# A change to a kernel

A Trainium2 kernel in raw Bass. Each change is traced through the code before it is run; then its result is given, and at the end why.

## The inputs

From the reference program:

~~~python
kernel_name = 'mk_sandwich_d1_jaxref_r8_631e5f'
~~~

The reference program's inputs, by name, type and shape:

~~~text
L0_attn_x: float32 [4, 512, 256]
L0_attn_Wq1: float32 [256, 128]
L0_attn_Wq2: float32 [128, 512]
L0_attn_Wk1: float32 [256, 128]
L0_attn_Wk2: float32 [128, 512]
L0_attn_Wv: float32 [256, 512]
L0_attn_Wo: float32 [512, 256]
L0_attn_norm_w: float32 [512]
L0_ffn_W1: float32 [6, 1024, 256]
L0_ffn_B1: float32 [6, 1024]
L0_ffn_W2: float32 [6, 256, 1024]
L0_ffn_B2: float32 [6, 256]
L0_ffn_LN_G: float32 [5, 256]
L0_ffn_LN_B: float32 [5, 256]
~~~

## The kernel

This version passes the check below.

~~~python
import numpy as np
import concourse.bass as bass
from concourse import mybir
from contextlib import ExitStack
NT = 4
NB = 6
TOK = 512
TAIL = 2
LAG = 3
RING = 4
EARLY = 2
XR = 4
HR = 4
SR = 2
EPS_LN = 1e-5
EPS_RMS = 1e-6
A_AT = [0.0, 20.4, 55.5, 91.9]
A_LONG = [22.0, 31.5, 43.7, 43.1]
F_AT = 50.01
W_AT = 10.46
F_MIX = 5.97
F_STEP = 2.62
LASTS = {"sync": 0.1, "scalar": 0.55, "vector": 0.6, "gpsimd": 1.2, "tensor": 1.29,
         "_st": 0.34, "_mv": 0.08, "_nm": 0.33, "_rs": 0.96, "_ve": 0.17, "ri": 0.96, "a": 0.34,
         "ms": 0.07, "pev": 0.4, "turn": 0.86, "zk": 0.65, "zq": 0.65, "rms": 0.8, "q": 4.7,
         "mulg": 0.69, "addb": 0.69, "addb2": 0.69, "x1": 0.69, "wp_hi": 0.95, "wp_lo": 1.2, "wv_lo": 2.3,
         "wo_lo": 2.3, "wo_scaled": 1.9, "fin0": 0.34, "fin1": 0.69}
HOP = 0.21
LAND = 2.1
RATE = 3e5
def arrange(queues, ring_free, slot_free, moved):
    todo = {e: sorted(q, key=lambda o: (o[0], o[1])) for e, q in queues.items()}
    order = {e: [] for e in queues}
    clock = {e: 0.0 for e in queues}
    ends, issued = {}, set()
    banks, bank_of, prior = [None] * (RING + EARLY), {}, {}
    shut = set()
    slots, slot_of = [None] * XR, {}
    wire = 0.0
    def lasts(e, done):
        if done is None:
            return LASTS[e] if e != "gpsimd" else 0.69
        return LASTS.get(done[0], LASTS.get(done[0][-3:], LASTS[e]))
    def free(places, freed_by, but=()):
        found = None
        for i, who in enumerate(places):
            if i in but:
                continue
            if who is None:
                at = 0.0
            elif freed_by[who] in ends:
                at = ends[freed_by[who]] + HOP
            else:
                continue
            if found is None or at < found[0]:
                found = (at, i)
        return found
    def start(e, o):
        t = clock[e]
        for w in o[2]:
            if w[0] == "after":
                if w[1] not in issued:
                    return None
            elif w[0] == "ring":
                f = free(banks, ring_free, shut)
                if f is None:
                    return None
                t = max(t, f[0])
                if w[1][0] == "turn" and w[1][1:3] not in slot_of:
                    f = free(slots, slot_free)
                    if f is None:
                        return None
            elif w[0] == "slot":
                if w[1:] not in slot_of:
                    return None
            elif w[0] == "claim":
                f = free(banks[w[1]:w[1] + 1], ring_free)
                if f is None:
                    return None
                t = max(t, f[0])
            elif w in ends:
                t = max(t, ends[w] + HOP)
            else:
                return None
        return t
    while any(todo.values()):
        best = None
        for e, q in todo.items():
            pick = None
            for o in (q[:1] if e == "sync" else q[:160]):
                t = start(e, o)
                if t is None:
                    continue
                rank = (max(t, clock[e] + 0.05), o[0], o[1])
                if pick is None or rank < pick[0]:
                    pick = (rank, t, o)
            if pick and (best is None or pick[1] < best[1]):
                best = (e, *pick[1:])
        assert best, [(e, q[0][0], q[0][4]) for e, q in todo.items() if q]
        e, t, o = best
        done = o[4]
        for w in o[2]:
            if w[0] == "ring":
                i = free(banks, ring_free, shut)[1]
                prior["ring", done] = banks[i] and ring_free[banks[i]]
                banks[i] = done
                bank_of[done] = i
                if done[0] == "turn" and done[1:3] not in slot_of:
                    i = free(slots, slot_free)[1]
                    prior["slot", *done[1:3]] = slots[i] and slot_free[slots[i]]
                    slots[i] = done[1:3]
                    slot_of[done[1:3]] = i
            elif w[0] == "claim":
                prior[w] = banks[w[1]] and ring_free[banks[w[1]]]
                shut.add(w[1])
        clock[e] = t + (0.1 if done in moved else lasts(e, done))
        if done:
            issued.add(done)
            ends[done] = clock[e]
            if done in moved:
                wire = max(wire, clock[e]) + moved[done] / RATE
                ends[done] = wire + LAND
        todo[e].remove(o)
        order[e].append(o)
    return order, bank_of, slot_of, prior
def f_key(g):
    return F_AT + F_MIX * min(g, 16) + F_STEP * max(g - 16, 0)
def sandwich(nc, x, wq1, wk1, wq2, wk2, wv, wo, nw, w1, b1, w2, b2, lng, lnb, ident_in, out):
    f32 = mybir.dt.float32
    f32r = mybir.dt.float32r
    ALU = mybir.AluOpType
    ACT = mybir.ActivationFunctionType
    ctx = ExitStack()
    with ctx:
        def sb(name, shape, dt=f32):
            return ctx.enter_context(nc.sbuf_tensor(name, shape, dt))
        X = sb("X", [128, NT, 4, 256])
        R = sb("R", [128, NT, 4, 256])
        XH = sb("XH", [128, XR, 2, TOK], f32r)
        XL = sb("XL", [128, XR, 2, TOK], f32r)
        WH = sb("WH", [128, 2, 4096], f32r)
        WL = sb("WL", [128, 2, 4096], f32r)
        STG = sb("STG", [128, SR, 1024])
        HF = sb("HF", [128, 3, TOK])
        HH = sb("HH", [128, HR, TOK], f32r)
        HL = sb("HL", [128, HR, TOK], f32r)
        GB = sb("GB", [128, 2, 3, 256])
        B20 = GB[:, 1, 2, :]
        FB = sb("FB", [128, TOK])
        AB = sb("AB", [128, 2, TOK])
        KB = sb("KB", [128, 2, TOK])
        QB = sb("QB", [128, 4, TOK])
        SB = sb("SB", [128, 4, TOK])
        UH = sb("UH", [128, 2, TOK], f32r)
        UL = sb("UL", [128, 2, TOK], f32r)
        OH = sb("OH", [128, 2, TOK], f32r)
        OL = sb("OL", [128, 2, TOK], f32r)
        B1 = sb("B1", [128, NB * 8])
        NW = sb("NW", [128, 4])
        ID = sb("ID", [128, 128])
        ONE = sb("ONE", [128, 1])
        WARM = sb("WARM", [128, 1])
        QU = sb("QU", [128, 1])
        MH = sb("MH", [128, 4])
        ST = sb("ST", [128, NT, 4, 6])
        MV = sb("MV", [128, NT, 4, 2])
        VE = sb("VE", [128, NT, 4])
        RS = sb("RS", [128, NT, 4])
        MS = sb("MS", [128, NT, 4])
        RI = sb("RI", [128, NT, 4])
        BK = [ctx.enter_context(nc.psum_tensor(f"BK{i}", [128, TOK], f32)) for i in range(8)]
        PA = [BK[6], BK[7]]
        ACC = [[BK[4], BK[5]], [BK[6], BK[7]]]
        queues = {e: [] for e in ("sync", "scalar", "vector", "gpsimd", "tensor")}
        sems, place = {}, {}
        ring_free, slot_free = {}, {}
        bank_of, slot_of, moved = {}, {}, {}
        def op(engine, key, waits, emit, done=None, step=1):
            queues[engine].append((key, len(queues[engine]), waits, emit, done, step))
        def product(key, waits, emit, done, freed):
            ring_free[done] = freed
            op("tensor", key, [*waits, ("ring", done)], lambda e: emit(e, bank_of[done]), done)
        def load(key, dst, src, name, waits=(), engine="sync"):
            moved[name] = 4 * int(np.prod(dst.shape))
            op(engine, key, waits, lambda e: e.dma_start(dst, src), name, 16)
        AW = {"q1": 0, "k1": 256, "q2": 512, "k2": 1024, "v": 1536, "o": 2560}
        raw = {"q1": R[:, 3, 0, :], "k1": R[:, 3, 1, :],
               "q2": R[:, 3, 2:4, :].rearrange("p a n -> p (a n)"),
               "k2": R[:, 2, 0:2, :].rearrange("p a n -> p (a n)"),
               "v": R[:, 1, :, :].rearrange("p a n -> p (a n)"),
               "o": STG[:, 0, :]}
        size = {"q1": 256, "k1": 256, "q2": 512, "k2": 512, "v": 1024, "o": 1024}
        srcs = {"q1": wq1, "k1": wk1, "q2": wq2, "k2": wk2, "v": wv, "o": wo}
        for c in range(4):
            load(-100 + c, X[:, 0, c, :], x[0][:, c, :], (f"ldx0{c}",),
                 engine="sync" if c % 2 == 0 else "scalar")
        for w, key in (("q1", -97), ("k1", -96), ("q2", -93), ("k2", -92), ("v", -91)):
            load(key, raw[w], srcs[w], ("ldw_" + w,), engine="scalar" if w in ("q1", "k1") else "sync")
        load(-95, ID[:, :], ident_in, ("ldid",))
        for t in range(1, NT):
            load(-80 + t, X[:, t, :, :], x[t], (f"ldx{t}",))
        load(-85, NW[:, :], nw, ("ldnw",))
        load(-84, raw["o"], srcs["o"], ("ldw_o",))
        load(-70, B1[:, :], b1, ("ldb1",))
        load(-69, B20, b2[0:1, :].to_broadcast([128, 256]), ("ldb2",))
        op("vector", -100, [], lambda e: e.memset(ONE[:, :], 1.0), ("one",))
        op("gpsimd", -100, [], lambda e: e.memset(MH[:, :], -0.5), ("mhalf",))
        op("gpsimd", -99, [], lambda e: e.memset(QU[:, :], 0.25), ("quarter",))
        op("scalar", -98, [("one",)], lambda e: e.activation(WARM[:, :], ONE[:, :], ACT.Silu), ("warm",))
        def split(key, src, hi, lo, name, ready, hi_waits=(), lo_waits=(), lo_engine="gpsimd"):
            op("scalar", key, [*ready, *hi_waits],
               lambda e: e.activation(hi, src, ACT.Copy), (name + "_hi",))
            op(lo_engine, key + 0.5, [(name + "_hi",), *ready, *lo_waits],
               lambda e: e.tensor_tensor(lo, src, hi.bitcast(f32), ALU.subtract), (name + "_lo",))
        for w, key in (("q1", -60), ("k1", -59), ("q2", -12.6), ("k2", -12.4), ("v", -12.2)):
            a = AW[w]
            split(key, raw[w], WH[:, 1, a:a + size[w]], WL[:, 1, a:a + size[w]], "w" + w,
                  [("ldw_" + w,)], lo_engine="vector" if w in ("q1", "k1") else "gpsimd")
        op("gpsimd", -2, [("ldw_o",), ("ldnw",)],
           lambda e: e.tensor_tensor(STG[:, 0, :].rearrange("p (m n) -> p m n", m=4),
                                     STG[:, 0, :].rearrange("p (m n) -> p m n", m=4),
                                     NW[:, :].unsqueeze(2).to_broadcast([128, 4, 256]), ALU.mult),
           ("wo_scaled",))
        split(0.5, raw["o"], WH[:, 1, 2560:3584], WL[:, 1, 2560:3584], "wo", [("wo_scaled",)])
        def piece(p):
            b, i = (p - 1) // 4, (p - 1) % 4
            src = (w1 if i < 2 else w2)[b][:, (i % 2) * 1024:(i % 2) * 1024 + 1024]
            return b, i, src, 1024 * i
        for p in range(1, 1 + 4 * NB):
            b, i, src, a = piece(p)
            if b == 0:
                key = W_AT + 9.0 * i
            else:
                key = f_key(32 * (b - 1)) + 12.0 + 14.0 * i
                if b == 1:
                    key = A_AT[3] + A_LONG[3] + 8.0 + 12.0 * i
            slot = p % SR
            freed = []
            if p >= SR:
                prev = p - SR
                freed = [("wo_lo",)] if prev == 0 else [("wp_lo", prev, 0), ("wp_lo", prev, 1)]
            load(key - 12 if b else -60 + i, STG[:, slot, :], src, (f"ldp{slot}", p), freed)
            if b == 0:
                free = []
            elif b == 1:
                free = [("proj", NT - 1, 3)]
            else:
                free = [("mm2", 4 * (b - 2) + 3, 7)]
            hi, lo = WH[:, b % 2, a:a + 1024], WL[:, b % 2, a:a + 1024]
            op("scalar", key, [(f"ldp{slot}", p), *free],
               lambda e, hi=hi, slot=slot: e.activation(hi, STG[:, slot, :], ACT.Copy), ("wp_hi", p))
            for h in range(2):
                part = slice(512 * h, 512 * h + 512)
                op("gpsimd", key + 1.5 + 2 * h, [("wp_hi", p), (f"ldp{slot}", p), *free],
                   lambda e, hi=hi, lo=lo, slot=slot, part=part: e.tensor_tensor(
                       lo[:, part], STG[:, slot, part], hi[:, part].bitcast(f32), ALU.subtract),
                   ("wp_lo", p, h))
        for b in range(NB - 1):
            key = -10.0 if b == 0 else f_key(24) if b == 1 else f_key(32 * (b - 1)) + 20
            free = [("addb2", 4 * b - 1)] if b else []
            for i, v in enumerate((lng[b:b + 1, :], lnb[b:b + 1, :], b2[b + 1:b + 2, :])):
                load(key + 0.01 * i, GB[:, b % 2, i, :], v.to_broadcast([128, 256]), (f"ldg{b % 2}", b, i), free)
        def stats(key, name, t, src, ready, gap=0.0):
            for c in range(4):
                op("vector", key + gap * c, [w for w in ready(c)],
                   lambda e, c=c: e.bn_stats(ST[:, t, c, :], src[:, c, :]), (name + "_st", t, c))
            for c in range(4):
                op("vector", key + gap * 4 + 0.01 * c, [(name + "_st", t, c)],
                   lambda e, c=c: e.bn_aggr(MV[:, t, c, :], ST[:, t, c, :]), (name + "_mv", t, c))
            op("gpsimd", key + gap * 4 + 0.5, [(name + "_mv", t, 3)],
               lambda e: e.tensor_scalar(VE[:, t, :], MV[:, t, :, 1], EPS_LN, 1.0, ALU.add, ALU.mult),
               (name + "_ve", t))
            op("gpsimd", key + gap * 4 + 0.6, [(name + "_ve", t), ("mhalf",)],
               lambda e: e.tensor_tensor(RS[:, t, :], VE[:, t, :], MH[:, :], ALU.pow),
               (name + "_rs", t))
        def norm(key, name, t, dst, src, gap=0.0, extra=()):
            for c in range(4):
                op("vector", key + gap * c, [(name + "_rs", t), *extra],
                   lambda e, c=c: e.tensor_scalar(dst[:, c, :], src[:, c, :], MV[:, t, c, 0:1],
                                                  RS[:, t, c:c + 1], ALU.subtract, ALU.mult),
                   (name + "_nm", t, c))
        def turn(key, name, t, ready, last_use, gap=1.2):
            slot_free[name, t] = last_use
            for k in range(2):
                def tr(e, bank, k=k):
                    for c in range(4):
                        m = e.transpose(bank[:, c * 128:(c + 1) * 128], R[:, t, c, k * 128:(k + 1) * 128], ID[:, :])
                    return m
                ev = ("turn", name, t, k)
                product(key + gap * k, [*ready, ("ldid",)], tr, ev, ("xlo", name, t, k))
                op("scalar", key + gap * k + 0.8, [ev, ("slot", name, t)],
                   lambda e, k=k, ev=ev: e.activation(XH[:, slot_of[name, t], k, :], bank_of[ev][:, :], ACT.Copy),
                   ("xhi", name, t, k))
                op("vector", key + gap * k + 1.5, [("xhi", name, t, k), ("slot", name, t)],
                   lambda e, k=k, ev=ev: e.tensor_tensor(XL[:, slot_of[name, t], k, :], bank_of[ev][:, :],
                                                         XH[:, slot_of[name, t], k, :].bitcast(f32), ALU.subtract),
                   ("xlo", name, t, k))
        def xt(name, t, k):
            return XH[:, slot_of[name, t], k, :], XL[:, slot_of[name, t], k, :]
        def mm3(e, dst, pairs, first=True, last=True, fresh=None):
            todo = []
            for (sh, sl), (mh, ml) in pairs:
                todo += [(sl, mh), (sh, ml), (sh, mh)]
            for i, (s, m) in enumerate(todo):
                r = e.matmul(dst, s, m, start=first and i == 0, stop=last and i == len(todo) - 1)
            return r
        def w_att(name, a, n):
            a += AW[name]
            return WH[:, 1, a:a + n], WL[:, 1, a:a + n]
        for t in range(NT):
            A, LONG = A_AT[t], A_LONG[t]
            x_in = (lambda c: [(f"ldx0{c}",)]) if t == 0 else (lambda c, t=t: [(f"ldx{t}",)])
            stats(A - 16, "l1", t, X[:, t], x_in, 0.5)
            raw_done = {0: [], 1: [("wv_lo",)], 2: [("wk2_lo",)], 3: [("wq1_lo",), ("wk1_lo",), ("wq2_lo",)]}[t]
            norm(A - 11, "l1", t, R[:, t], X[:, t], 0.5, raw_done)
            turn(A - 7.5, "l1", t, [("l1_nm", t, 3)], ("v", t, 3))
            for q in range(2):
                w = ("q1", "k1")[q]
                ev = ("u", t, q)
                def up(e, bank, w=w, t=t):
                    return mm3(e, bank[:, :], [(w_att(w, 128 * k, 128), xt("l1", t, k)) for k in range(2)])
                product(A - 3 + q, [("xlo", "l1", t, 1), (f"w{w}_lo",)], up, ev, ("ulo", t, q))
                ufree = [] if t < 1 else [("zq" if q == 0 else "zk", t - 1, 3)]
                op("scalar", A - 2 + q, [ev, *ufree],
                   lambda e, q=q, ev=ev: e.activation(UH[:, q, :], bank_of[ev][:, :], ACT.Copy), ("uhi", t, q))
                op("vector", A - 1.4 + q, [("uhi", t, q), *ufree],
                   lambda e, q=q, ev=ev: e.tensor_tensor(UL[:, q, :], bank_of[ev][:, :],
                                                         UH[:, q, :].bitcast(f32), ALU.subtract), ("ulo", t, q))
            for m in range(4):
                ev = ("zq", t, m)
                product(A + 0.8 * m, [("ulo", t, 0), ("wq2_lo",)] + ([("after", ("v", t - 1, 3))] if t else []),
                        lambda e, bank, m=m: mm3(e, bank[:, :], [(w_att("q2", 128 * m, 128), (UH[:, 0, :], UL[:, 0, :]))]),
                        ev, ("zc", t, m))
                used = [(n, t - 1, m) for n in ("osq", "ohi", "olo")] if t else []
                op("vector", A + 0.9 + 0.8 * m, [ev, *used],
                   lambda e, m=m, ev=ev: e.tensor_copy(QB[:, m, :], bank_of[ev][:, :]), ("zc", t, m))
            def silu(e):
                for m in range(4):
                    r = e.activation(QB[:, m, :], QB[:, m, :], ACT.Silu)
                return r
            op("scalar", A + 4.5, [("zc", t, m) for m in range(4)], silu, ("q", t))
            for m in range(4):
                M = A + 2.0 + (LONG - 2) / 4 * m
                i = 4 * t + m
                p = i % 2
                def before(name, d=2, i=i):
                    return [(name, (i - d) // 4, (i - d) % 4)] if i >= d else []
                zk, v = ("zk", t, m), ("v", t, m)
                product(M, [("ulo", t, 1), ("wk2_lo",)],
                        lambda e, bank, m=m: mm3(e, bank[:, :], [(w_att("k2", 128 * m, 128), (UH[:, 1, :], UL[:, 1, :]))]),
                        zk, ("t1", t, m))
                product(M + 1.0, [("xlo", "l1", t, 1), ("wv_lo",), ("after", zk)],
                        lambda e, bank, m=m, t=t: mm3(e, bank[:, :], [(w_att("v", 512 * k + 128 * m, 128), xt("l1", t, k))
                                                                      for k in range(2)]),
                        v, ("kv", t, m))
                ab, kb, qb, hb = AB[:, p, :], KB[:, p, :], QB[:, m, :], SB[:, m, :]
                op("scalar", M + 1.0, [zk, *before("t2", 1)],
                   lambda e, zk=zk: e.activation(FB[:, :], bank_of[zk][:, :], ACT.Tanh, scale=0.5), ("t1", t, m))
                op("scalar", M + 1.7, [("t1", t, m), ("quarter",), *before("scan")],
                   lambda e, kb=kb: e.activation(kb, FB[:, :], ACT.Tanh, scale=0.25, bias=QU[:, :]), ("t2", t, m))
                op("vector", M + 2.4, [("t2", t, m), *before("scan")],
                   lambda e, ab=ab, kb=kb: e.tensor_scalar(ab, kb, 0.5, 0.5, ALU.mult, ALU.add), ("a", t, m))
                op("vector", M + 3.3, [v, ("a", t, m)],
                   lambda e, kb=kb, v=v: e.scalar_tensor_tensor(kb, kb, -1.0, bank_of[v][:, :], ALU.add, ALU.mult),
                   ("kv", t, m))
                op("vector", M + 4.8, [("kv", t, m), ("a", t, m)] + ([("rms", t - 1)] if t else []),
                   lambda e, ab=ab, kb=kb, hb=hb: e.tensor_tensor_scan(hb, ab, kb, 0.0, ALU.mult, ALU.add),
                   ("scan", t, m))
                op("gpsimd", M + 6.0, [("scan", t, m), ("q", t)],
                   lambda e, qb=qb, hb=hb: e.tensor_tensor(qb, qb, hb, ALU.mult), ("o", t, m))
                op("scalar", M + 7.4, [("o", t, m), *before("proj")],
                   lambda e, qb=qb, p=p: e.activation(OH[:, p, :], qb, ACT.Copy), ("ohi", t, m))
                op("scalar", M + 8.0, [("o", t, m)],
                   lambda e, qb=qb, hb=hb: e.activation(hb, qb, ACT.Square), ("osq", t, m))
                op("vector", M + 8.1, [("o", t, m), ("ohi", t, m), *before("proj")],
                   lambda e, qb=qb, p=p: e.tensor_tensor(OL[:, p, :], qb, OH[:, p, :].bitcast(f32), ALU.subtract),
                   ("olo", t, m))
                def proj(e, p=p, m=m):
                    wh, wl = w_att("o", 256 * m, 256)
                    for c in range(4):
                        oh, ol = (h[:, p, c * 128:(c + 1) * 128] for h in (OH, OL))
                        dst = PA[c // 2][:, (c % 2) * 256:(c % 2) * 256 + 256]
                        for i, (s, w) in enumerate(((ol, wh), (oh, wl), (oh, wh))):
                            r = e.matmul(dst, s, w, start=(m == 0 and c % 2 == 0 and i == 0),
                                         stop=(m == 3 and i == 2), skip_group_check=True)
                    return r
                op("tensor", M + 8.8, [("olo", t, m), ("ohi", t, m), ("wo_lo",)]
                   + ([("after", ("proj", t, m - 1))] if m else [("pev", t - 1, 3)] if t else []), proj, ("proj", t, m))
            for m in range(1, 4):
                op("gpsimd", A + 2.0 + (LONG - 2) / 4 * m + 8.6,
                   [("osq", t, m), ("osq", t, 0) if m == 1 else ("ssum", t, m - 1)],
                   lambda e, m=m: e.tensor_tensor(SB[:, 0, :], SB[:, 0, :], SB[:, m, :], ALU.add), ("ssum", t, m))
            def rms(e, bank):
                for c in range(4):
                    r = e.matmul(bank[:, c:c + 1], SB[:, 0, c * 128:(c + 1) * 128], ONE[:, :],
                                 start=(c == 0), stop=True, skip_group_check=True)
                return r
            Z = M + 9.5
            product(Z, [("ssum", t, 3), ("one",)], rms, ("rms", t), ("ms", t))
            op("vector", Z + 0.3, [("rms", t)],
               lambda e, t=t: e.tensor_scalar(MS[:, t, :], bank_of["rms", t][:, 0:4], 0.25 / 512, EPS_RMS,
                                              ALU.mult, ALU.add), ("ms", t))
            op("gpsimd", Z + 0.5, [("ms", t), ("mhalf",)],
               lambda e, t=t: e.tensor_tensor(RI[:, t, :], MS[:, t, :], MH[:, :], ALU.pow), ("ri", t))
            for c in range(4):
                op("vector", Z + 1.6 + 0.3 * c, [("ri", t), *(("proj", t, m) for m in range(4)), ("turn", "l1", t, 1)],
                   lambda e, t=t, c=c: e.tensor_scalar(R[:, t, c, :], PA[c // 2][:, (c % 2) * 256:(c % 2) * 256 + 256],
                                                       RI[:, t, c:c + 1], -0.5, ALU.mult, ALU.mult), ("pev", t, c))
            stats(Z + 3, "l2", t, R[:, t], lambda c, t=t: [("pev", t, c)], 0.4)
            norm(Z + 6.5, "l2", t, R[:, t], R[:, t], 0.3)
            for c in range(4):
                op("gpsimd", Z + 7.5 + 0.6 * c, [("l2_nm", t, c)],
                   lambda e, t=t, c=c: e.tensor_tensor(X[:, t, c, :], X[:, t, c, :], R[:, t, c, :], ALU.add),
                   ("x1", t, c))
            stats(Z + 9, "l3", t, X[:, t], lambda c, t=t: [("x1", t, c)], 0.4)
            norm(Z + 13.5, "l3", t, R[:, t], X[:, t], 0.3)
            turn(Z + 15, "l3", t, [("l3_nm", t, 3)], ("mm1", t, 7))
            for c in range(4):
                op("gpsimd", Z + 17.5 + 0.01 * c, [("turn", "l3", t, 1)],
                   lambda e, t=t, c=c: e.tensor_tensor(R[:, t, c, :], R[:, t, c, :], B20, ALU.add),
                   ("addb2", t) if c == 3 else None)
        for n in range(4 * NB):
            b, t = n // 4, n % 4
            src = "l3" if b == 0 else f"f{b - 1}"
            acc = 0 if n < 2 else (n + 1) % 2
            for j in range(8):
                g = 8 * n + j
                K = f_key(g)
                def at(name, d, g=g):
                    return [(name, (g - d) // 8, (g - d) % 8)] if g >= d else []
                ev = ("mm1", n, j)
                if j == 0:
                    steps2 = []
                def mm1(e, bank, b=b, t=t, j=j, src=src):
                    return mm3(e, bank[:, :], [((WH[:, b % 2, 1024 * k + 128 * j:1024 * k + 128 * j + 128],
                                                 WL[:, b % 2, 1024 * k + 128 * j:1024 * k + 128 * j + 128]),
                                                xt(src, t, k)) for k in range(2)])
                product(K, [("xlo", src, t, 1), *(("wp_lo", 1 + 4 * b + i, h) for i in range(2) for h in range(2))], mm1, ev, ("ghi", n, j))
                hf, hs = g % 3, g % HR
                bias = B1[:, 8 * b + j:8 * b + j + 1]
                op("scalar", K + 1.5, [("mm1", n, j), *at("hlo", 3), ("ldb1",)],
                   lambda e, ev=ev, hf=hf, bias=bias: e.activation(HF[:, hf, :], bank_of[ev][:, :], ACT.Gelu, bias=bias),
                   ("gf", n, j))
                op("scalar", K + 2.2, [("mm1", n, j), *at("mm2", HR)],
                   lambda e, ev=ev, hs=hs, bias=bias: e.activation(HH[:, hs, :], bank_of[ev][:, :], ACT.Gelu, bias=bias),
                   ("ghi", n, j))
                op("vector", K + 2.9, [("gf", n, j), ("ghi", n, j), *at("mm2", HR)],
                   lambda e, hf=hf, hs=hs: e.tensor_tensor(HL[:, hs, :], HF[:, hf, :], HH[:, hs, :].bitcast(f32),
                                                           ALU.subtract), ("hlo", n, j))
                def mm2(e, b=b, n=n, j=j, hs=hs, acc=acc, chunks=range(4)):
                    a = 2048 + 256 * j
                    wh, wl = WH[:, b % 2, a:a + 256], WL[:, b % 2, a:a + 256]
                    for c in chunks:
                        oh, ol = (h[:, hs, c * 128:(c + 1) * 128] for h in (HH, HL))
                        dst = ACC[acc][c // 2][:, (c % 2) * 256:(c % 2) * 256 + 256]
                        for i, (s, w) in enumerate(((ol, wh), (oh, wl), (oh, wh))):
                            r = e.matmul(dst, s, w, start=(j == 0 and c % 2 == 0 and i == 0),
                                         stop=(j == 7 and i == 2), skip_group_check=True)
                    return r
                steps2.append(mm2)
                free = [("after", ("mm2", n, j - 1))]
                if j == 0:
                    free = ([("claim", RING + i) for i in range(EARLY)] if n == 0 else [("y", 0, 1)] if n == 1 else
                            [("pev", NT - 1, 3)] if n == 2 else [("y", 1, 1)] if n == 3 else [("y", n - 2, 1)])
                if n == 4 * NB - 1 and j >= 8 - TAIL:
                    continue
                op("tensor", f_key(g + LAG) + 1.3, [("hlo", n, j), ("ghi", n, j), *(("wp_lo", 3 + 4 * b + i, h) for i in range(2) for h in range(2)), *free],
                   mm2, ("mm2", n, j))
            E = f_key(8 * n + 7 + LAG) + 3.0
            if n == 4 * NB - 1:
                for h in range(2):
                    def both(e, h=h):
                        for f in steps2[8 - TAIL:]:
                            r = f(e, chunks=(2 * h, 2 * h + 1))
                        return r
                    op("tensor", E - 2 + h, [*(x for j in range(8 - TAIL, 8) for x in (("hlo", n, j), ("ghi", n, j))),
                                             ("after", ("mm2", n, 7 - TAIL))], both, ("end", h))
            for h in range(2):
                op("vector", E + 0.7 * h, [("end", h) if n == 4 * NB - 1 else ("mm2", n, 7), ("addb2", n)],
                   lambda e, n=n, t=t, h=h, acc=acc: e.tensor_tensor(
                       R[:, t, 2 * h:2 * h + 2, :].rearrange("p a n -> p (a n)"), ACC[acc][h][:, :],
                       R[:, t, 2 * h:2 * h + 2, :].rearrange("p a n -> p (a n)"), ALU.add), ("y", n, h))
            name = f"f{b}"
            sp = 1.0 if n < 4 * NB - 4 else 0.3 if n < 4 * NB - 1 else 0.0
            stats(E + 1.5 * sp, name, t, R[:, t], lambda c, n=n: [("y", n, c // 2)], 1.3 * sp)
            norm(E + 9 * sp, name, t, R[:, t], R[:, t], 1.3 * sp)
            if b < NB - 1:
                for i, (nm, o) in enumerate((("mulg", ALU.mult), ("addb", ALU.add))):
                    for c in range(4):
                        wait = ([("ldg%d" % (b % 2), b, 2), (name + "_nm", t, c)] if i == 0 else [("mulg", n, c)])
                        op("gpsimd", E + 14 + 3 * i + 0.5 * c, wait,
                           lambda e, t=t, c=c, b=b, i=i, o=o: e.tensor_tensor(R[:, t, c, :], R[:, t, c, :],
                                                                              GB[:, b % 2, i, :], o), (nm, n, c))
                turn(E + 20, name, t, [("addb", n, 3)], ("mm1", n + 4, 7), 2.6)
                for c in range(4):
                    op("gpsimd", E + 24 + 0.5 * c, [("turn", name, t, 1)],
                       lambda e, t=t, c=c, b=b: e.tensor_tensor(R[:, t, c, :], R[:, t, c, :],
                                                                GB[:, b % 2, 2, :], ALU.add),
                       ("addb2", n + 4) if c == 3 else None)
            else:
                for c in range(4):
                    eng = "gpsimd" if c % 2 else "vector"
                    op(eng, E + 5 + 0.01 * c, [(name + "_nm", t, c)],
                       lambda e, t=t, c=c: e.tensor_tensor(R[:, t, c, :], R[:, t, c, :], X[:, t, c, :], ALU.add),
                       (f"fin{c % 2}", t, c))
                    load(E + 6 + 0.01 * c, out[t][:, c, :], R[:, t, c, :], ("stored", t, c), [(f"fin{c % 2}", t, c)])
        op("sync", 1e9, [("stored", NT - 1, 3)], lambda e: None)
        order, banks, slots, prior = arrange(queues, ring_free, slot_free, moved)
        bank_of.update((d, BK[i]) for d, i in banks.items())
        slot_of.update(slots)
        owner = {}
        for e, q in order.items():
            for key, _, waits, emit, done, step in q:
                if done is None:
                    continue
                s = done[0]
                if s not in sems:
                    sems[s] = [ctx.enter_context(nc.semaphore("s_" + s)), 0]
                    owner[s] = e
                assert owner[s] == e, s
                sems[s][1] += step
                place[done] = sems[s][1]
        def resolve(w):
            return prior[w] if w[0] in ("ring", "slot", "claim") else None if w[0] == "after" else w
        def issue(eng, name):
            seen = {}
            for key, _, waits, emit, done, step in order[name]:
                for w in waits:
                    w = resolve(w)
                    if w is None:
                        continue
                    s, v = w[0], place[w]
                    if seen.get(s, 0) < v:
                        seen[s] = v
                        eng.wait_ge(sems[s][0], v)
                last = emit(eng)
                if done is not None:
                    last.then_inc(sems[done[0]][0], step)
        block = ctx.enter_context(nc.Block())
        @block.sync
        def _(eng):
            issue(eng, "sync")
        @block.scalar
        def _(eng):
            issue(eng, "scalar")
        @block.vector
        def _(eng):
            issue(eng, "vector")
        @block.gpsimd
        def _(eng):
            issue(eng, "gpsimd")
        @block.tensor
        def _(eng):
            issue(eng, "tensor")
def kernel(**inputs):
    import concourse.bacc as bacc
    from concourse.bass_utils import run_bass_kernel_spmd
    a = {k[3:]: np.asarray(v) for k, v in inputs.items()}
    feat = {
        "x": a["attn_x"].reshape(4, 4, 128, 256).transpose(0, 2, 1, 3),
        "wq1": a["attn_Wq1"].reshape(2, 128, 128).transpose(1, 0, 2).reshape(128, 256),
        "wk1": a["attn_Wk1"].reshape(2, 128, 128).transpose(1, 0, 2).reshape(128, 256),
        "wq2": a["attn_Wq2"],
        "wk2": a["attn_Wk2"],
        "wv": a["attn_Wv"].reshape(2, 128, 512).transpose(1, 0, 2).reshape(128, 1024),
        "wo": a["attn_Wo"].reshape(4, 128, 256).transpose(1, 0, 2).reshape(128, 1024),
        "nw": a["attn_norm_w"].reshape(4, 128).T,
        "w1": a["ffn_W1"].transpose(0, 2, 1).reshape(6, 2, 128, 1024).transpose(0, 2, 1, 3).reshape(6, 128, 2048),
        "b1": a["ffn_B1"].reshape(6, 8, 128).transpose(2, 0, 1).reshape(128, 48),
        "w2": a["ffn_W2"].transpose(0, 2, 1).reshape(6, 8, 128, 256).transpose(0, 2, 1, 3).reshape(6, 128, 2048),
        "b2": a["ffn_B2"],
        "lng": a["ffn_LN_G"],
        "lnb": a["ffn_LN_B"],
        "ident": np.eye(128, dtype=np.float32),
    }
    nc = bacc.Bacc("TRN2", target_bir_lowering=False, num_devices=1)
    arrays, args = {}, []
    for name, v in feat.items():
        v = np.ascontiguousarray(v)
        arrays[f"in_{name}"] = v
        args.append(nc.dram_tensor(f"in_{name}", v.shape, mybir.dt.from_np(v.dtype), kind="ExternalInput").ap())
    out = nc.dram_tensor("out_0", (4, 128, 4, 256), mybir.dt.float32, kind="ExternalOutput").ap()
    sandwich(nc, *args, out)
    r = run_bass_kernel_spmd(nc, [arrays], core_ids=[0])
    got = np.asarray(r.results[0]["out_0"])
    return got.transpose(0, 2, 1, 3).reshape(4, 512, 256)
~~~

## The check

Each version is built for the chip and then run in the instruction-level simulator with its race detector on. The run must end, and the outputs must be finite and agree with the reference within bounds. A version can fail by a data race, a semaphore race, a deadlock, NaN or inf, wrong values, a read of memory that it has not written, or a refusal by the build. The simulator fills memory that was never written with NaN and refuses most reads of bytes that still belong to an earlier tile.

## Change 1, to the kernel above

~~~diff
--- before.py
+++ after.py
@@ -5,13 +5,14 @@
 NT = 4
 NB = 6
 TOK = 512
-TAIL = 2
+TAIL = 4
 LAG = 3
 RING = 4
 EARLY = 2
 XR = 4
 HR = 4
 SR = 2
+SPIN = 17
 EPS_LN = 1e-5
 EPS_RMS = 1e-6
 A_AT = [0.0, 20.4, 55.5, 91.9]
@@ -24,7 +25,7 @@
          "_st": 0.34, "_mv": 0.08, "_nm": 0.33, "_rs": 0.96, "_ve": 0.17, "ri": 0.96, "a": 0.34,
          "ms": 0.07, "pev": 0.4, "turn": 0.86, "zk": 0.65, "zq": 0.65, "rms": 0.8, "q": 4.7,
          "mulg": 0.69, "addb": 0.69, "addb2": 0.69, "x1": 0.69, "wp_hi": 0.95, "wp_lo": 1.2, "wv_lo": 2.3,
-         "wo_lo": 2.3, "wo_scaled": 1.9, "fin0": 0.34, "fin1": 0.69}
+         "wo_lo": 2.3, "spin": 6.0, "idle_in": 0.5, "ua": 0.9, "u": 0.46, "_ng": 0.2, "_ct": 0.42, "wo_scaled": 1.9, "fin0": 0.34, "fin1": 0.69}
 HOP = 0.21
 LAND = 2.1
 RATE = 3e5
@@ -206,6 +207,12 @@
         op("vector", -100, [], lambda e: e.memset(ONE[:, :], 1.0), ("one",))
         op("gpsimd", -100, [], lambda e: e.memset(MH[:, :], -0.5), ("mhalf",))
         op("gpsimd", -99, [], lambda e: e.memset(QU[:, :], 0.25), ("quarter",))
+        op("gpsimd", -98, [], lambda e: e.memset(OH[:, 0, :].bitcast(f32), 1.0), ("idle_in",))
+        def spin(e):
+            for i in range(SPIN):
+                r = e.matmul(PA[1][:, :], OH[:, 0, 0:128], OH[:, 0, :], start=True, stop=True)
+            return r
+        op("tensor", -100, [("idle_in",)], spin, ("spin",))
         op("scalar", -98, [("one",)], lambda e: e.activation(WARM[:, :], ONE[:, :], ACT.Silu), ("warm",))
         def split(key, src, hi, lo, name, ready, hi_waits=(), lo_waits=(), lo_engine="gpsimd"):
             op("scalar", key, [*ready, *hi_waits],
@@ -215,7 +222,7 @@
         for w, key in (("q1", -60), ("k1", -59), ("q2", -12.6), ("k2", -12.4), ("v", -12.2)):
             a = AW[w]
             split(key, raw[w], WH[:, 1, a:a + size[w]], WL[:, 1, a:a + size[w]], "w" + w,
-                  [("ldw_" + w,)], lo_engine="vector" if w in ("q1", "k1") else "gpsimd")
+                  [("ldw_" + w,)], lo_waits=[("l1_nm", 0, 3)], lo_engine="vector" if w in ("q1", "k1") else "gpsimd")
         op("gpsimd", -2, [("ldw_o",), ("ldnw",)],
            lambda e: e.tensor_tensor(STG[:, 0, :].rearrange("p (m n) -> p m n", m=4),
                                      STG[:, 0, :].rearrange("p (m n) -> p m n", m=4),
@@ -317,14 +324,25 @@
             for q in range(2):
                 w = ("q1", "k1")[q]
                 ev = ("u", t, q)
-                def up(e, bank, w=w, t=t):
-                    return mm3(e, bank[:, :], [(w_att(w, 128 * k, 128), xt("l1", t, k)) for k in range(2)])
-                product(A - 3 + q, [("xlo", "l1", t, 1), (f"w{w}_lo",)], up, ev, ("ulo", t, q))
+                half = ("ua", t, q)
+                def up_hi(e, bank, w=w, t=t):
+                    for k in range(2):
+                        (wh, wl), (xh, xl) = w_att(w, 128 * k, 128), xt("l1", t, k)
+                        e.matmul(bank[:, :], wl, xh, start=(k == 0), stop=False)
+                        r = e.matmul(bank[:, :], wh, xh, start=False, stop=False)
+                    return r
+                def up_lo(e, w=w, t=t, half=half):
+                    for k in range(2):
+                        (wh, wl), (xh, xl) = w_att(w, 128 * k, 128), xt("l1", t, k)
+                        r = e.matmul(bank_of[half][:, :], wh, xl, start=False, stop=(k == 1))
+                    return r
+                product(A - 3 + q, [("xhi", "l1", t, 1), (f"w{w}_lo",)], up_hi, half, ("ulo", t, q))
+                op("tensor", A - 2.9 + q, [("xlo", "l1", t, 1), ("after", half)], up_lo, ev)
                 ufree = [] if t < 1 else [("zq" if q == 0 else "zk", t - 1, 3)]
                 op("scalar", A - 2 + q, [ev, *ufree],
-                   lambda e, q=q, ev=ev: e.activation(UH[:, q, :], bank_of[ev][:, :], ACT.Copy), ("uhi", t, q))
+                   lambda e, q=q, half=half: e.activation(UH[:, q, :], bank_of[half][:, :], ACT.Copy), ("uhi", t, q))
                 op("vector", A - 1.4 + q, [("uhi", t, q), *ufree],
-                   lambda e, q=q, ev=ev: e.tensor_tensor(UL[:, q, :], bank_of[ev][:, :],
+                   lambda e, q=q, half=half: e.tensor_tensor(UL[:, q, :], bank_of[half][:, :],
                                                          UH[:, q, :].bitcast(f32), ALU.subtract), ("ulo", t, q))
             for m in range(4):
                 ev = ("zq", t, m)
@@ -419,6 +437,30 @@
                 op("gpsimd", Z + 17.5 + 0.01 * c, [("turn", "l3", t, 1)],
                    lambda e, t=t, c=c: e.tensor_tensor(R[:, t, c, :], R[:, t, c, :], B20, ALU.add),
                    ("addb2", t) if c == 3 else None)
+        def last_tile(E, n, t, acc):
+            for c in range(4):
+                K = E + 1.4 * c
+                op("vector", K, [("end", c), ("addb2", n)],
+                   lambda e, c=c: e.tensor_tensor(R[:, t, c, :], ACC[acc][c // 2][:, (c % 2) * 256:(c % 2) * 256 + 256],
+                                                  R[:, t, c, :], ALU.add), ("yl", c))
+                op("vector", K + 0.4, [("yl", c)], lambda e, c=c: e.bn_stats(ST[:, t, c, :], R[:, t, c, :]), ("z_st", c))
+                op("vector", K + 0.5, [("z_st", c)], lambda e, c=c: e.bn_aggr(MV[:, t, c, :], ST[:, t, c, :]), ("z_mv", c))
+                op("gpsimd", K + 0.8, [("z_mv", c)],
+                   lambda e, c=c: e.tensor_scalar(VE[:, t, c:c + 1], MV[:, t, c, 1:2], EPS_LN, 1.0, ALU.add, ALU.mult),
+                   ("z_ve", c))
+                op("gpsimd", K + 0.9, [("z_ve", c), ("mhalf",)],
+                   lambda e, c=c: e.tensor_tensor(RS[:, t, c:c + 1], VE[:, t, c:c + 1], MH[:, 0:1], ALU.pow),
+                   ("z_rs", c))
+                op("scalar", K + 0.8, [("z_mv", c)],
+                   lambda e, c=c: e.activation(MS[:, t, c:c + 1], MV[:, t, c, 0:1], ACT.Copy, scale=-1.0), ("z_ng", c))
+                op("scalar", K + 0.9, [("z_ng", c)],
+                   lambda e, c=c: e.activation(HF[:, c % 2, 256 * (c // 2):256 * (c // 2) + 256], R[:, t, c, :],
+                                               ACT.Identity, bias=MS[:, t, c:c + 1]), ("z_ct", c))
+                op("vector", K + 2.0, [("z_ct", c), ("z_rs", c)],
+                   lambda e, c=c: e.scalar_tensor_tensor(R[:, t, c, :], HF[:, c % 2, 256 * (c // 2):256 * (c // 2) + 256],
+                                                         RS[:, t, c:c + 1], X[:, t, c, :], ALU.mult, ALU.add),
+                   ("fin0", t, c))
+                load(K + 3, out[t][:, c, :], R[:, t, c, :], ("stored", t, c), [("fin0", t, c)])
         for n in range(4 * NB):
             b, t = n // 4, n % 4
             src = "l3" if b == 0 else f"f{b - 1}"
@@ -468,15 +510,17 @@
                    mm2, ("mm2", n, j))
             E = f_key(8 * n + 7 + LAG) + 3.0
             if n == 4 * NB - 1:
-                for h in range(2):
-                    def both(e, h=h):
+                for c in range(4):
+                    def both(e, c=c):
                         for f in steps2[8 - TAIL:]:
-                            r = f(e, chunks=(2 * h, 2 * h + 1))
+                            r = f(e, chunks=(c,))
                         return r
-                    op("tensor", E - 2 + h, [*(x for j in range(8 - TAIL, 8) for x in (("hlo", n, j), ("ghi", n, j))),
-                                             ("after", ("mm2", n, 7 - TAIL))], both, ("end", h))
+                    op("tensor", E - 2 + 0.5 * c, [*(x for j in range(8 - TAIL, 8) for x in (("hlo", n, j), ("ghi", n, j))),
+                                                   ("after", ("mm2", n, 7 - TAIL))], both, ("end", c))
+                last_tile(E, n, t, acc)
+                continue
             for h in range(2):
-                op("vector", E + 0.7 * h, [("end", h) if n == 4 * NB - 1 else ("mm2", n, 7), ("addb2", n)],
+                op("vector", E + 0.7 * h, [("mm2", n, 7), ("addb2", n)],
                    lambda e, n=n, t=t, h=h, acc=acc: e.tensor_tensor(
                        R[:, t, 2 * h:2 * h + 2, :].rearrange("p a n -> p (a n)"), ACC[acc][h][:, :],
                        R[:, t, 2 * h:2 * h + 2, :].rearrange("p a n -> p (a n)"), ALU.add), ("y", n, h))
~~~

### Trace

1. The hunks in order.
 - Constants: `TAIL` 2 to 4, new `SPIN = 17`, new `LASTS` entries used only by the order planner.
 - `idle_in` and `spin`: gpsimd memset of `OH[:, 0, :]`, then 17 matmuls into `PA[1]` (`BK[7]`); semaphores `s_idle_in`, `s_spin`.
 - `split`: `lo_waits=[("l1_nm", 0, 3)]` on five weight splits.
 - `up` becomes `up_hi` (done `("ua", t, q)`, owns the ring bank) and `up_lo` (done `("u", t, q)`).
 - `last_tile`: new epilogue for n = 23 over `R`, `ST`, `MV`, `VE`, `RS`, `MS`, `HF`, `X`, `out`; semaphores `yl`, `z_*`.
 - `end` goes from two ops, one per half, to four ops, one per chunk c; the n = 23 branch then takes `continue`.

2. `TAIL = 4`. For n = 23, j = 4..7 the separate `mm2` is skipped. g = 188..191, so hs = 0, 1, 2, 3: four distinct slots of `HH`/`HL`. `ghi` at g = 191 waits `at("mm2", HR)` = `("mm2", 23, 3)`, which is still emitted. `HF` needs only `hlo` three back, at most `("hlo", 23, 4)`. `steps2[4:]` holds j = 4..7. The `end` ops wait `("after", ("mm2", 23, 3))`, an issued op. No cycle, and no slot is overwritten early.

3. `spin` operands. Who writes `OH[:, 0, :]` first? `memset(OH[:, 0, :].bitcast(f32), 1.0)`, 512 words per partition, and spin waits `("idle_in",)`. Stationary 128 columns, moving 512, output 512 fp32: one bank. The operand is typed f32r although its writer wrote through an fp32 view. 1.0 survives any rounding, but whether a builder check objects to that producer is not settled by these lines; the Trainium skill does not say.

4. Does `spin` collide with later users of `BK[7]` or `OH[:, 0]`? The planner's ring covers `BK[0..5]`, so `BK[7]` is first used again by `proj(0, 0)` on the same engine, which starts its own group. The first other writer of `OH[:, 0]` is `ohi(0, 0)`, with `before("proj")` empty at i = 0. Its chain is `o` to `scan` to `kv` to `("v", 0, 0)`, a tensor op behind spin. The planner starts spin near 0.7 because no other tensor op has loaded inputs by then. The Trainium skill (TensorE) states that MATMULs start and complete in program order, so spin's read is finished. Closed by `kv` waiting `v`.

5. `lo_waits`. Can `("l1_nm", 0, 3)` be behind a weight's lo part? Tile 0's `raw_done` is `[]`, so its norm needs only its own statistics. Tile 1 waits `wv_lo`, tile 2 `wk2_lo`, tile 3 the q1, k1 and q2 parts; all of these follow tile 0. The planner appends an op only once its waits have ended, so each queue order agrees. Closed.

6. `up_hi`/`up_lo`. The products per k are wl·xh and wh·xh, then wh·xl: the same three as `mm3`, in another order. `start` is true once, at k = 0 of `up_hi`; `stop` once, at k = 1 of `up_lo`. `up_hi` waits `("xhi", "l1", t, 1)`; at q = 0 the k = 0 half sits earlier on the scalar queue, because its transpose is planned first, and the count in `s_xhi` includes it. `up_lo` waits `("xlo", "l1", t, 1)`.

7. Bank lifetime of the split product. `ring_free[half] = ("ulo", t, q)`, and both consumers use `bank_of[half]`. `uhi` waits `ev`, the final part; `ulo` waits `uhi`. Other matmuls between the halves go to other banks, because the ring keeps this one until `ulo`. `up_lo` has `("after", half)`, so it is queued later on the same engine. Closed.

8. `last_tile` data apart from PSUM, t = 3. `HF[:, c % 2, 256 * (c // 2): ...]` gives c = 0 slot 0 first half, c = 1 slot 1 first half, c = 2 slot 0 second half, c = 3 slot 1 second half: disjoint. Their last readers, `hlo` of g = 189 and 190, precede every `end`, and `z_ct` follows `z_ng`, `z_mv`, `yl`, `end`. `z_ct` reads `R` before `fin0` overwrites it, by the `("z_ct", c)` wait. `MS` holds minus the mean, so `HF` is y − mean, and `fin0` computes it times `RS` plus `X`. The values are right.

9. Semaphore owners. `("fin0", 3, c)` is on vector, as the even chunks of other tiles are; `stored` is on sync only. Sixteen stores at 16 give 256, and the final sync wait on `("stored", 3, 3)`, the last by key, is for the full 256. `end` reaches 1, 2, 3, 4 from tensor alone. No wait is met by a wrong increment.

10. The four `end` ops and their readers, in banks. n = 23 gives `acc = (23 + 1) % 2 = 0`, so `ACC[0] = [BK[4], BK[5]]`. `mm2` writes `ACC[acc][c // 2][:, (c % 2) * 256: ...]`: c = 0 is `BK[4]` columns 0..255, c = 1 is `BK[4]` columns 256..511, c = 2 and 3 the same in `BK[5]`. Each `end` is 4 steps of 3 matmuls, 12 matmuls of 256 columns.

11. What keeps the reader of chunk 0 apart from the writer of chunk 1? The vector op is `op("vector", K, [("end", c), ("addb2", n)], ... ACC[acc][c // 2] ...)`. At c = 0 it starts once `s_end` is 1. Tensor's `end` 1 has the same `hlo`/`ghi` waits as `end` 0 plus an `after`, which resolves to no wait. Tensor therefore goes straight on with 12 matmuls into `BK[4]` while `yl` 0 reads `BK[4]`, on all 128 partitions of both.

12. Do disjoint columns save it? The Trainium skill's PSUM page says that a TensorE write and a VectorE access of one bank and quadrant at the same time collide even on disjoint columns, and that the hardware does not stall. Before the change `both(h)` wrote chunks 2h and 2h + 1, the whole of `ACC[acc][h]`, and the reader waited `("end", h)`; the bank was finished before its read. Now `yl` 0 against `end` 1 in `BK[4]` and `yl` 2 against `end` 3 in `BK[5]` have no order either way.

13. Could another wait delay `yl` 0 past `end` 1? `("addb2", 23)` was signalled long before, since mm2 of tile 23 needs the same tile's turned input and the planner places it earlier; it has no link to `end` 1. Tensor has no wait on `yl`. The unordered pair stands on every schedule.

14. Weighing. The spin, the weight waits, the split product and the epilogue values close. The certain fault is the unordered tensor write and vector read of one PSUM bank in the tail. The fp32 view of the f32r memset is a smaller doubt about the build, and detection at byte rather than bank granularity is the remaining chance of a pass. The forecast is a PSUM bank conflict between `end` 1 and `yl` 0.

Verdict before the run: it fails with a data race (chance of passing: 27 in 100).

### Result

The version was refused by the build.

~~~text
AssertionError: [('sync', 155.0, ('ldp1', 7)), ('scalar', 76.09, ('ghi', 0, 4)), ('vector', 76.79, ('hlo', 0, 4)), ('gpsimd', 110.17500000000001, ('o', 3, 1)), ('tensor', 69.22, ('mm2', 0, 0))]
  line 627, in kernel: sandwich(nc, *args, out)
  line 552, in sandwich: order, banks, slots, prior = arrange(queues, ring_free, slot_free, moved)
  line 100, in arrange: assert best, [(e, q[0][0], q[0][4]) for e, q in todo.items() if q]
~~~

## Trying a fix

The planner ran dry. `gpsimd` names `("o", 3, 1)`, so every `wp_lo` of block 0 is planned. `vector` and `scalar` name `hlo` and `ghi` (0, 4), so `hlo(0, 0)` and `gf(0, 4)`, hence `mm1(0, 4)`, are planned too. `mm2(0, 0)` therefore lacks only its claims on banks 4 and 5. A bank taken by `mm1` at g >= 4 is freed by `ghi`, which waits for `mm2` at g - 4: once one holds bank 4 or 5, the claim and `ghi(0, 4)` wait on each other. The new durations, `spin` and `lo_waits` likely shifted the greedy order into this. A repair must plan `mm2` at g - HR before `mm1` at g; tuning numbers would leave the cycle possible. Steps 11 to 13's unordered `end` 1 and `yl` 0 in `BK[4]` need ordering too.

~~~diff
--- before.py
+++ after.py
@@ -441,5 +441,5 @@
             for c in range(4):
                 K = E + 1.4 * c
-                op("vector", K, [("end", c), ("addb2", n)],
+                op("vector", K, [("end", c | 1), ("addb2", n)],
                    lambda e, c=c: e.tensor_tensor(R[:, t, c, :], ACC[acc][c // 2][:, (c % 2) * 256:(c % 2) * 256 + 256],
                                                   R[:, t, c, :], ALU.add), ("yl", c))
@@ -478,5 +478,6 @@
                                                  WL[:, b % 2, 1024 * k + 128 * j:1024 * k + 128 * j + 128]),
                                                 xt(src, t, k)) for k in range(2)])
-                product(K, [("xlo", src, t, 1), *(("wp_lo", 1 + 4 * b + i, h) for i in range(2) for h in range(2))], mm1, ev, ("ghi", n, j))
+                product(K, [("xlo", src, t, 1), *(("after", w) for w in at("mm2", HR)),
+                            *(("wp_lo", 1 + 4 * b + i, h) for i in range(2) for h in range(2))], mm1, ev, ("ghi", n, j))
                 hf, hs = g % 3, g % HR
                 bias = B1[:, 8 * b + j:8 * b + j + 1]
~~~

An `mm1` at g >= 4 now takes a bank only after the `mm2` its `ghi` needs is planned, so attention work can drain banks 4 and 5 and the claims succeed. The edges match key order and name only emitted `mm2` ops. `c | 1` finishes each bank's writes before `yl` reads it. The risks are another bank cycle in the re-timed attention plan, a `ghi` planned ahead of its `gf`, and the fp32 memset feeding f32r matmuls. Chance of passing: 77 in 100.

The patched version passed the check.

The run confirms that `arrange` now finds an order, and the fault is cured for the check; nothing ran on a chip. "A repair must plan" is too strong: barring `mm1` from banks 4 and 5 also breaks this cycle. If a later `mm1` held the bank, its own `ghi` is in the cycle, not `ghi(0, 4)`. `c | 1`, whose need is proven by no run, gives up overlap within a bank. `ghi` still frees a bank that `gf` reads, without waiting for `gf`.

## Why change 1 failed

The rule comes from the code: an op may take a bank early only if its release does not depend on an op that must still claim that bank. `free(banks, ring_free, shut)` bars banks 4 and 5 only after the claim, so nothing kept `mm1` out of them before it. The same lines stood in the first kernel. Only its greedy order, with other durations and ops, avoided the cycle. The message prints no banks, so which `mm1` held bank 4 or 5 is not shown.

On a chip. The build refuses this version, so no program exists and nothing reaches a chip.

The trace in hindsight. No step visited the `claim` against the ring. Step 2 closed with "No cycle" for the tail only, and step 7 closed with "the ring keeps this one until `ulo`", assuming the planner still finds an order after the new `spin`, `ua`, `u` and `lo_waits` shift it. The printed `ring_free` of `mm1`, `at("mm2", HR)` and the two claims showed a cycle that only placement avoided. A hand run of `arrange` would decide it.

Step 4's start "near 0.7" is wrong: gpsimd first spends 1.2 on `mhalf` and 1.2 on `quarter`, then 0.5 on `idle_in`, so spin starts no earlier than 2.9 + 0.21 = 3.11.

Step 3's doubt about the fp32 view fell away: the patched version keeps that memset and was built.

Steps 11 to 13 and step 14's "certain fault" concern a program that was never built, so no run shows whether the check reports that PSUM conflict. The missing order is read from the code. The forecast of step 14 and the verdict were wrong about how the version fails: the build stopped in `arrange`, before any race check could run.

To carry over. When a change adds ops or waits to a kernel ordered by a greedy planner, check that no op can hold a bank another op must claim while its release waits on that claim; an earlier successful order does not carry over.
